# A change to a kernel

A Trainium2 kernel in raw Bass. Each change is traced through the code before it is run; then its result is given, and at the end why.

## The inputs

From the reference program:

~~~python
kernel_name = 'mk_xattn_seq_d1_seqx_r2_015b94'
~~~

The reference program's inputs, by name, type and shape:

~~~text
x: float32 [2, 2048, 640]
ctx_2048: float32 [2, 77, 1024]
L0_xattn_Wq: float32 [640, 640]
L0_xattn_Wk: float32 [640, 1024]
L0_xattn_Wv: float32 [640, 1024]
L0_xattn_Wk_ip: float32 [640, 1024]
L0_xattn_Wv_ip: float32 [640, 1024]
L0_xattn_Wo: float32 [640, 640]
L0_xattn_bo: float32 [640]
~~~

## The kernel

This version passes the check below. Parts that the changes do not touch are left out, as marked.

~~~python
import numpy as np
from contextlib import ExitStack
import concourse.bass as bass
from concourse import mybir
F32 = mybir.dt.float32
F32R = mybir.dt.float32r
F16 = mybir.dt.float16
ALU = mybir.AluOpType
ACT = mybir.ActivationFunctionType
AX_X = mybir.AxisListType.X
HEADS = 20
P = 128
TB = 512
def xattn_kernel(nc, x, ctx, wq, wk, wv, wo, bo, out):
    NB, _, G, _ = x.shape
    C = G * P
    HG = HEADS // G
    D = C // HEADS
    CC = ctx.shape[1]
    BL = ctx.shape[2]
    B = 2
    L = BL // B
    BPB = NB // B
    NU = NB * G
    TT = TB // P
    SCALE = float(D) ** -0.5
    TINY = 1e-30
    WARM_UP = 8
    RS = 3
    KR = 3 * D + 1
    def exists(t):
        return not isinstance(t, int) or 0 <= t < NB
    def shift(t, g, n):
        return t + (g + n) // G, (g + n) % G
    def nth(t, g):
        return t * G + g
    def slot_uses(t, g):
        return t * len(range(g % RS, G, RS)) + g // RS + 1
    def slot_before(t, g):
        back = next(n for n in range(1, 2 * G) if (g - n) % G % RS == g % RS)
        return shift(t, g, -back)
    def out_tiles(t, g):
        if isinstance(t, int):
            if (t, g) == (NB - 1, G - 2):
                return [(NB - 2, G - 3), (NB - 2, G - 2)]
            if (t, g) == (NB - 1, G - 1):
                return [(NB - 2, G - 1)]
            if t >= NB or (t, g) < (1, 1):
                return []
        return [(t - 1, g - 1) if g >= 1 else (t - 2, G - 1)]
    def filling(t, g):
        return isinstance(t, int) and t * G + g <= G
    def value_group(t, g):
        return (nth(t, g) + 1,) if isinstance(t, int) and -1 <= nth(t, g) < G - 1 else ()
    def query_group(t, g):
        return (nth(t, g) + 3,) if isinstance(t, int) and -2 <= nth(t, g) < G - 3 else ()
    def wo_chunks(t, g):
        return {0: (0, 1), G - 1: ()}.get(g, (g + 1,)) if isinstance(t, int) and t == 0 else ()
    def is_last(t):
        return isinstance(t, int) and t == NB - 1
    def x_split_at(t, g):
        if g != 3 or (isinstance(t, int) and not 1 <= t < NB - 1):
            return None
        return t + 1
    def attn_split_at(t, g):
        if isinstance(t, int) and (t, g) == (NB - 1, G - 1):
            return NB - 1, (0, 1, 2)
        if isinstance(t, int) and t == NB:
            return NB - 1, (3, 4) if g == 0 else ()
        return (t - 1, range(G)) if g == 0 and exists(t - 1) else (t, ())
    def run(engine, step, first, end):
        for g in (G - 2, G - 1):
            step(-1, g)
        for t in range(first):
            for g in range(G):
                step(t, g)
        with engine.Fori(first, end) as t:
            for g in range(G):
                step(t, g)
        for t in range(end, NB):
            for g in range(G):
                step(t, g)
        step(NB, 0)
    LOOP = (2, NB - 2)
    LOOP_PE = (BPB + 1, NB - 1)
    DVE_CHUNKS, POOL_CHUNKS = (1, 3), (0, 2, 4)
    DVE_HEADS, POOL_HEADS = (0,), (1, 2, 3)
    with ExitStack() as stack:
        def sb(name, shape, dt, into=stack):
            return into.enter_context(nc.sbuf_tensor(name, shape, dt))
        def sem(name):
            return stack.enter_context(nc.semaphore(name))
        def sems(name, n):
            return [sem(f"{name}{i}") for i in range(n)]
        wq_hi = sb("wq_hi", [P, G, C], F32R)
        with ExitStack() as start_up:
            wq_sb = sb("wq_sb", [P, G, C], F32, start_up)
        wq_lo = sb("wq_lo", [P, G, C], F32R)
        wo_hi = sb("wo_hi", [P, G, C], F32R)
        with ExitStack() as start_up:
            wo_sb = sb("wo_sb", [P, G, C], F32, start_up)
        wo_lo = sb("wo_lo", [P, G, C], F32R)
        k_packed = sb("k_packed", [P, HG, G, BL], F32R)
        head_mask = sb("head_mask", [P, HG], F32)
        k_diag = sb("k_diag", [P, G, B, HG * L], F32R)
        v_hi = sb("v_hi", [L, B, C], F16)
        v_lo = sb("v_lo", [L, B, C], F16)
        v_scale = sb("v_scale", [P, G], F32)
        v_inv = sb("v_inv", [P, G], F32)
        bias = sb("bias", [P, G], F32)
        ident = sb("ident", [P, P], F32)
        ones = sb("ones", [L, D], F16)
        x_f = sb("x_f", [P, G, TB], F32)
# ... lines 114 to 128 left out
        rden = sb("rden", [P, TB], F32)
        attn = sb("attn", [P, G, TB], F32)
        with ExitStack() as start_up:
            wv_sb = sb("wv_sb", [P, G, CC * P], F32, start_up)
            ctx_sb = sb("ctx_sb", [P, CC, BL], F32, start_up)
            vT = sb("vT", [P, BL], F32, start_up)
        attn_hi = sb("attn_hi", [P, G, TB], F32R)
        attn_lo = sb("attn_lo", [P, G, TB], F32R)
        x_res = sb("x_res", [P, RS, TB], F32)
        out_sb = sb("out_sb", [P, RS, TB], F32)
        def bank(name):
            return stack.enter_context(nc.psum_tensor(name, [P, 512], F32))
        ps_q, ps_o, ps_pv, ps_den = bank("ps_q"), bank("ps_o"), bank("ps_pv"), bank("ps_den")
        ps_s = [bank("ps_s0"), bank("ps_s1")]
        ps_m = [bank("ps_m0"), bank("ps_m1")]
        ps_mT = ps_m[0][0:HG * TT, 512 - P:512]
        ps_k = [ps_s[0], ps_s[1], ps_pv, ps_den, ps_o]
        ps_v, ps_vt = ps_o[:, 0:BL], ps_o[0:L, 512 - B * P:512]
        ps_last = [ps_q, ps_m[0], ps_m[1], ps_o, ps_s[0]]
        def out_bank(t, k):
            if is_last(t):
                return ps_last[k]
            return ps_q if isinstance(t, int) and (t, k) == (NB - 2, G - 2) else ps_o
        bias_in, ctx_in = sem("bias_in"), sems("ctx_in", CC // 2)
        wq_in, wo_in, x_in = sems("wq_in", G), sems("wo_in", G), sems("x_in", G)
        wk_in, wv_in = sems("wk_in", CC), sems("wv_in", G)
        kpack_in = sem("kpack_in")
        wq_hi_done, wq_lo_done = sem("wq_hi_done"), sem("wq_lo_done")
        wo_hi_done, wo_lo_done = sem("wo_hi_done"), sem("wo_lo_done")
        warm_ready = sem("warm_ready")
        zero_done, ident_done, mask_done, const_done = sem("zero_done"), sem("ident_done"), sem("mask_done"), sem("const_done")
        kproj_done, khi_done, klo_done, diag_done = sem("kproj_done"), sem("khi_done"), sem("klo_done"), sem("diag_done")
        vproj_done, vscale_done, vT_done = sem("vproj_done"), sem("vscale_done"), sem("vT_done")
        vtr_done, vhi_done, vlo_done = sem("vtr_done"), sem("vhi_done"), sem("vlo_done")
        xhi_done, xlo_dve, xlo_pool = sem("xhi_done"), sem("xlo_dve"), sem("xlo_pool")
        q_chunks, qhi_done, qlo_done = sem("q_chunks"), sem("qhi_done"), sem("qlo_done")
        pack_in = sems("pack_in", RS)
        PACK = 16 * (3 + 1)
# ... lines 167 to 170 left out
        rden_done, norm_done = sem("rden_done"), sem("norm_done")
        ahi_done, alo_dve, alo_pool = sem("ahi_done"), sem("alo_dve"), sem("alo_pool")
        o_chunks, outs_done = sem("o_chunks"), sem("outs_done")
        res_in, out_in = sems("res_in", RS), sems("out_in", RS)
# ... lines 175 to 177 left out
        def _(sp):
            def load_x(t, chunks):
                for c in chunks:
                    if exists(t - 1):
                        sp.wait_ge(q_chunks, G * nth(t - 1, 0) + c + 1)
                    sp.dma_start(x_f[:, c, :], x[t, :, c, :]).then_inc(x_in[c], 16)
# ... lines 184 to 198 left out
            def load_max(t, g):
                sp.wait_ge(mT_copied, nth(t, g) + 1)
                sp.dma_start(q_packed[3 * D:KR, g % RS, :, :].bitcast(F32).rearrange("o i (a c) -> o (i a) c", c=P),
                             mxT[:, g % RS, :].bitcast(F32)).then_inc(pack_in[g % RS], 16)
# ... lines 203 to 208 left out
            def step(t, g):
                if exists(shift(t, g, 1)[0]):
                    load_max(*shift(t, g, 1))
                xt = t + 2 if g == G - 1 else t + 1
                if exists(xt) and not (isinstance(xt, int) and xt == 0):
                    early = isinstance(xt, int) and xt == 1
                    load_x(xt, ({G - 1: (0, 1), 0: (2, 3), 1: (4,)} if early else
                                {G - 1: (0,), 0: (1,), 1: (2,), 2: (3, 4)}).get(g, ()))
                for c in wo_chunks(t, g):
                    sp.dma_start(wo_sb[:, c, :], wo[:, c, :]).then_inc(wo_in[c], 16)
                if exists(shift(t, g, 2)[0]):
                    pack_q(*shift(t, g, 2))
            run(sp, step, *LOOP)
        @block.gpsimd
        def _(pool):
            nc.gpsimd.memset(ident[:, :], 0.0).then_inc(zero_done, 1)
            pool.wait_ge(zero_done, 1)
            nc.gpsimd.affine_select(out=ident[:, :], in_=ident[:, :], compare_op=ALU.not_equal, fill=1.0,
                                    base=0, pattern=[[-1, P]], channel_multiplier=1).then_inc(ident_done, 1)
            pool.wait_ge(ident_done, 1)
            nc.gpsimd.memset(k_packed[3 * D:KR, :, :, :].bitcast(F32), -1.0).then_inc(const_done, 1)
            pool.wait_ge(const_done, 1)
            nc.gpsimd.memset(ones[:, :], 1.0).then_inc(const_done, 1)
            def x_low(t, chunks):
                for c in chunks:
                    pool.wait_ge(xhi_done, G * t + c + 1)
                    nc.gpsimd.tensor_tensor(x_lo[:, c, :], x_f[:, c, :], x_hi[:, c, :].bitcast(F32),
                                            ALU.subtract).then_inc(xlo_pool, 1)
            def p_low(t, g, i):
                pool.wait_ge(phi_done, HG * nth(t, g) + i + 1)
                pool.wait_ge(pf_done, HG * nth(t, g) + i + 1)
                if exists(shift(t, g, -1)[0]):
                    pool.wait_ge(pv_done, nth(t, g))
                nc.gpsimd.tensor_tensor(p_lo[:, i, :], p_f[:, i, :], p_hi[:, i, :],
                                        ALU.subtract).then_inc(plo_pool, 1)
            def attn_low(t, chunks):
                for c in chunks:
                    pool.wait_ge(ahi_done, G * t + c + 1)
                    nc.gpsimd.tensor_tensor(attn_lo[:, c, :], attn[:, c, :], attn_hi[:, c, :].bitcast(F32),
                                            ALU.subtract).then_inc(alo_pool, 1)
            x_low(0, POOL_CHUNKS)
            def wo_low(c):
                pool.wait_ge(wo_hi_done, c + 1)
                nc.gpsimd.tensor_tensor(wo_lo[:, c, :], wo_sb[:, c, :], wo_hi[:, c, :].bitcast(F32),
                                        ALU.subtract).then_inc(wo_lo_done, 1)
            def step(t, g):
                xt, (at, chunks) = x_split_at(t, g), attn_split_at(t, g)
                mine = [c for c in POOL_CHUNKS if c in chunks]
                if xt is not None:
                    x_low(xt, POOL_CHUNKS[:2])
                if exists(t):
                    p_low(t, g, 1)
                if xt is not None:
                    x_low(xt, POOL_CHUNKS[2:])
                attn_low(at, mine[:1])
                if exists(t):
                    p_low(t, g, 2)
                    p_low(t, g, 3)
                attn_low(at, mine[1:])
                if isinstance(t, int) and (t, g) == (0, 2):
                    x_low(1, POOL_CHUNKS)
                for c in wo_chunks(*shift(t, g, -1)):
                    wo_low(c)
            run(pool, step, *LOOP)
        @block.scalar
        def _(act):
            def x_high(t, chunks):
                for c in chunks:
                    act.wait_ge(x_in[c], 16 * (t + 1))
                    if exists(t - 1):
                        act.wait_ge(q_chunks, G * nth(t - 1, G - 1) + c + 1)
                    nc.scalar.copy(x_hi[:, c, :], x_f[:, c, :]).then_inc(xhi_done, 1)
            def start_k():
                for g in range(G):
                    act.wait_ge(kproj_done, g + 1)
                    nc.scalar.copy(k_hi[:, g, :], ps_k[g][:, 0:BL]).then_inc(khi_done, 1)
            def diagonal_k(b, heads):
                act.wait_ge(mask_done, 1)
                act.wait_ge(khi_done, G)
                for i in heads:
                    nc.scalar.mul(k_diag[:, :, b, L * i:L * (i + 1)],
                                  k_hi[:, :, L * b:L * (b + 1)].bitcast(F32),
                                  head_mask[:, i:i + 1]).then_inc(diag_done, 1)
            def w_high(w_in, w_sb, w_hi, done, chunks):
                for c in chunks:
                    act.wait_ge(w_in[c], 16)
                    nc.scalar.copy(w_hi[:, c, :], w_sb[:, c, :]).then_inc(done, 1)
            def v_high(g):
                act.wait_ge(vtr_done, B * (g + 1))
                nc.scalar.copy(v_hi[:, :, P * g:P * (g + 1)],
                               ps_vt.rearrange("l (b c) -> l b c", b=B)).then_inc(vhi_done, 1)
            def q_high(t, g):
                act.wait_ge(q_chunks, G * (nth(t, g) + 1))
                if exists(slot_before(t, g)[0]):
                    act.wait_ge(s_done, HG * (nth(*slot_before(t, g)) + 1))
                nc.scalar.copy(q_hi[:, g % RS, :], ps_q[:, :]).then_inc(qhi_done, 1)
            def attn_high(t, chunks):
                for c in chunks:
                    act.wait_ge(norm_done, G * t + c + 1)
                    if exists(t - 1):
                        act.wait_ge(o_chunks, G * nth(t - 1, G - 1) + c + 1)
                    nc.scalar.copy(attn_hi[:, c, :], attn[:, c, :]).then_inc(ahi_done, 1)
            def exponentials(t, g, i):
                act.wait_ge(s_done, HG * nth(t, g) + i + 1)
                if exists(shift(t, g, -1)[0]):
                    if i in DVE_HEADS:
                        act.wait_ge(plo_dve, len(DVE_HEADS) * (nth(t, g) - 1) + DVE_HEADS.index(i) + 1)
                    else:
                        act.wait_ge(plo_pool, len(POOL_HEADS) * (nth(t, g) - 1) + POOL_HEADS.index(i) + 1)
                nc.scalar.activation(p_f[:, i, :], ps_s[i % 2][0:L, :], ACT.Exp,
                                     scale=SCALE).then_inc(pf_done, 1)
                if exists(shift(t, g, -1)[0]):
                    act.wait_ge(pv_done, nth(t, g))
                nc.scalar.activation(p_hi[:, i, :], ps_s[i % 2][0:L, :], ACT.Exp,
                                     scale=SCALE).then_inc(phi_done, 1)
            def copy_max(t, g):
                act.wait_ge(mT_done, nth(t, g) + 1)
                if exists(slot_before(t, g)[0]):
                    act.wait_ge(s_done, HG * (nth(*slot_before(t, g)) + 1))
                nc.scalar.copy(mxT[:, g % RS, :], ps_mT).then_inc(mT_copied, 1)
            def load_residual(t, k):
                if is_last(t):
                    return
                if exists(slot_before(t, k)[0]):
                    act.wait_ge(outs_done, nth(*slot_before(t, k)) + 1)
                act.dma_start(x_res[:, k % RS, :], x[t, :, k, :]).then_inc(res_in[k % RS], 16)
            def store(t, k):
                act.wait_ge(outs_done, nth(t, k) + 1)
                if is_last(t):
                    act.dma_start(out[t, k], x_f[:, k, :]).then_inc(last_in, 16)
                    return
                act.dma_start(out[t, k], out_sb[:, k % RS, :]).then_inc(out_in[k % RS], 16)
            w_high(wq_in, wq_sb, wq_hi, wq_hi_done, (0,))
            x_high(0, range(G))
            start_k()
            diagonal_k(0, range(HG))
            def step(t, g):
                xt, (at, chunks) = x_split_at(t, g), attn_split_at(t, g)
                if xt is not None:
                    x_high(xt, range(0, 3))
                if exists(t):
                    exponentials(t, g, 0)
                    exponentials(t, g, 1)
                for tile in out_tiles(*shift(t, g, -1)):
                    store(*tile)
                if xt is not None:
                    x_high(xt, range(3, G))
                attn_high(at, [c for c in (0, 1) if c in chunks])
                if exists(t):
                    exponentials(t, g, 2)
                for v in value_group(t, g):
                    v_high(v)
                if exists(shift(t, g, 1)[0]):
                    copy_max(*shift(t, g, 1))
                if exists(t):
                    exponentials(t, g, 3)
                attn_high(at, [c for c in (2, 3) if c in chunks])
                for tile in out_tiles(*shift(t, g, 1)):
                    load_residual(*tile)
                attn_high(at, [c for c in (4,) if c in chunks])
                if exists(shift(t, g, 2)[0]):
                    q_high(*shift(t, g, 2))
                if isinstance(t, int) and (t, g) == (0, 2):
                    x_high(1, range(G))
                w_high(wq_in, wq_sb, wq_hi, wq_hi_done, query_group(t, g))
                if isinstance(t, int) and t == 0 and g <= 1:
                    diagonal_k(1, range(HG // 2 * g, HG // 2 * (g + 1)))
                w_high(wo_in, wo_sb, wo_hi, wo_hi_done, wo_chunks(*shift(t, g, -1)))
            run(act, step, *LOOP)
            for k in range(G):
                store(NB - 1, k)
            for i in range(RS):
                act.wait_ge(out_in[i], 16 * (NB - 1) * len(range(i, G, RS)))
            act.wait_ge(last_in, 16 * G)
        @block.vector
        def _(dve):
            def start_k():
                for g in range(G):
                    dve.wait_ge(khi_done, g + 1)
                    nc.vector.tensor_tensor(k_lo[:, g, :], ps_k[g][:, 0:BL], k_hi[:, g, :].bitcast(F32),
                                            ALU.subtract).then_inc(klo_done, 1)
            def wq_low(chunks):
                for c in chunks:
                    dve.wait_ge(wq_hi_done, c + 1)
                    nc.vector.tensor_tensor(wq_lo[:, c, :], wq_sb[:, c, :],
                                            wq_hi[:, c, :].bitcast(F32), ALU.subtract).then_inc(wq_lo_done, 1)
            def scale_v(g):
                dve.wait_ge(vproj_done, g + 1)
                nc.vector.tensor_reduce(v_scale[:, g:g + 1], ps_v, AX_X, ALU.max,
                                        apply_absolute_value=True).then_inc(vscale_done, 1)
                dve.wait_ge(vscale_done, 3 * g + 1)
                nc.vector.tensor_scalar(v_scale[:, g:g + 1], v_scale[:, g:g + 1], TINY, None,
                                        ALU.max).then_inc(vscale_done, 1)
                dve.wait_ge(vscale_done, 3 * g + 2)
                nc.vector.reciprocal(v_inv[:, g:g + 1], v_scale[:, g:g + 1]).then_inc(vscale_done, 1)
                dve.wait_ge(vscale_done, 3 * g + 3)
                nc.vector.tensor_scalar(vT[:, :], ps_v, v_inv[:, g:g + 1], None, ALU.mult).then_inc(vT_done, 1)
            def v_low(g):
                dve.wait_ge(vhi_done, g + 1)
                nc.vector.tensor_tensor(v_lo[:, :, P * g:P * (g + 1)], ps_vt.rearrange("l (b c) -> l b c", b=B),
                                        v_hi[:, :, P * g:P * (g + 1)], ALU.subtract).then_inc(vlo_done, 1)
            def x_low(t, chunks):
                for c in chunks:
                    dve.wait_ge(xhi_done, G * t + c + 1)
                    nc.vector.tensor_tensor(x_lo[:, c, :], x_f[:, c, :], x_hi[:, c, :].bitcast(F32),
                                            ALU.subtract).then_inc(xlo_dve, 1)
            def q_low(t, g):
                dve.wait_ge(qhi_done, nth(t, g) + 1)
                nc.vector.tensor_tensor(q_lo[:, g % RS, :], ps_q[:, :], q_hi[:, g % RS, :].bitcast(F32),
                                        ALU.subtract).then_inc(qlo_done, 1)
            def reduce_max(t, g, tt):
                dve.wait_ge(ms_done, TT * nth(t, g) + tt + 1)
                if exists(slot_before(t, g)[0]):
                    dve.wait_ge(mT_done, nth(*slot_before(t, g)) + 1)
                nc.vector.tensor_reduce(mx[:, g % RS, :, tt],
                                        ps_m[tt % 2][:, 0:HG * L].rearrange("p (h k) -> p h k", k=L),
                                        AX_X, ALU.max).then_inc(max_done, 1)
            def p_low(t, g, i):
                dve.wait_ge(phi_done, HG * nth(t, g) + i + 1)
                dve.wait_ge(pf_done, HG * nth(t, g) + i + 1)
                nc.vector.tensor_tensor(p_lo[:, i, :], p_f[:, i, :], p_hi[:, i, :],
                                        ALU.subtract).then_inc(plo_dve, 1)
            def invert_den(t, g):
                dve.wait_ge(pv_done, nth(t, g) + 1)
                nc.vector.transpose(rden[:, :], ps_den[:, :]).then_inc(den_done, 1)
                dve.wait_ge(den_done, nth(t, g) + 1)
                nc.vector.reciprocal(rden_t[:, :], rden[:, 0:TB:D]).then_inc(inv_done, 1)
                dve.wait_ge(inv_done, nth(t, g) + 1)
                nc.vector.transpose(rden[:, :], rden_t[:, :].unsqueeze(2).to_broadcast([P, TB // D, D])
                                    ).then_inc(rden_done, 1)
            def normalise(t, g):
                dve.wait_ge(rden_done, nth(t, g) + 1)
                if exists(t - 1):
                    if g in DVE_CHUNKS:
                        dve.wait_ge(alo_dve, len(DVE_CHUNKS) * (t - 1) + DVE_CHUNKS.index(g) + 1)
                    else:
                        dve.wait_ge(alo_pool, len(POOL_CHUNKS) * (t - 1) + POOL_CHUNKS.index(g) + 1)
                nc.vector.scalar_tensor_tensor(attn[:, g, :], ps_pv[:, :], v_scale[:, g:g + 1], rden[:, :],
                                               ALU.mult, ALU.mult).then_inc(norm_done, 1)
            def attn_low(t, c):
                dve.wait_ge(ahi_done, G * t + c + 1)
                nc.vector.tensor_tensor(attn_lo[:, c, :], attn[:, c, :], attn_hi[:, c, :].bitcast(F32),
                                        ALU.subtract).then_inc(alo_dve, 1)
            def finish_out(t, k):
                if is_last(t):
                    dve.wait_ge(last_done, k + 1)
                    nc.vector.scalar_tensor_tensor(x_f[:, k, :], out_bank(t, k)[:, :], bias[:, k:k + 1],
                                                   x_f[:, k, :], ALU.add, ALU.add).then_inc(outs_done, 1)
                    return
                dve.wait_ge(o_chunks, G * (nth(t, k) + 1))
                dve.wait_ge(res_in[k % RS], 16 * slot_uses(t, k))
                if exists(slot_before(t, k)[0]):
                    dve.wait_ge(out_in[k % RS], 16 * slot_uses(*slot_before(t, k)))
                nc.vector.scalar_tensor_tensor(out_sb[:, k % RS, :], out_bank(t, k)[:, :], bias[:, k:k + 1],
                                               x_res[:, k % RS, :], ALU.add, ALU.add).then_inc(outs_done, 1)
            nc.vector.memset(v_hi[:, 0, 0:TB], 1.0).then_inc(warm_ready, 1)
            dve.wait_ge(ident_done, 1)
            nc.vector.tensor_reduce(head_mask[:, :], ident[:, :].rearrange("p (d i) -> p i d", i=HG),
                                    AX_X, ALU.max).then_inc(mask_done, 1)
            wq_low((0,))
            x_low(0, DVE_CHUNKS)
            start_k()
            dve.wait_ge(bias_in, 16)
            def step(t, g):
                xt, (at, chunks) = x_split_at(t, g), attn_split_at(t, g)
                last_t, last_g = shift(t, g, -1)
                if isinstance(t, int) and t == NB:
                    attn_low(at, 3)
                if xt is not None:
                    x_low(xt, DVE_CHUNKS[:1])
                for v in value_group(t, g):
                    scale_v(v)
                if exists(shift(t, g, 1)[0]):
                    reduce_max(*shift(t, g, 1), 0)
                    reduce_max(*shift(t, g, 1), 1)
                if exists(t):
                    p_low(t, g, 0)
                if exists(shift(t, g, 1)[0]):
                    reduce_max(*shift(t, g, 1), 2)
                    reduce_max(*shift(t, g, 1), 3)
                if xt is not None:
                    x_low(xt, DVE_CHUNKS[1:])
                for v in value_group(t, g):
                    v_low(v)
                if exists(last_t):
                    invert_den(last_t, last_g)
                    normalise(last_t, last_g)
                for tile in out_tiles(t, g):
                    finish_out(*tile)
                if 1 in chunks:
                    attn_low(at, 1)
                if exists(shift(t, g, 2)[0]):
                    q_low(*shift(t, g, 2))
                if 1 in chunks and 3 in chunks:
                    attn_low(at, 3)
                wq_low(query_group(t, g))
                if isinstance(t, int) and (t, g) == (0, 2):
                    x_low(1, DVE_CHUNKS)
            run(dve, step, *LOOP)
            for k in range(G):
                finish_out(NB - 1, k)
        @block.tensor
        def _(pe):
            def warm_up():
                pe.wait_ge(warm_ready, 1)
                for _ in range(WARM_UP):
                    nc.tensor.matmul(ps_q[:, :], v_hi[:, 0, 0:P], v_hi[:, 0, 0:TB], start=True, stop=True)
            def start_k():
                for c in range(CC):
                    pe.wait_ge(ctx_in[c // 2], 16)
                    pe.wait_ge(wk_in[c], 16)
                    for g in range(G):
                        last = nc.tensor.matmul(ps_k[g][:, 0:BL], wk_sb[:, c, P * g:P * (g + 1)], ctx_sb[:, c, :],
                                                start=(c == 0), stop=(c == CC - 1))
                        if c == CC - 1:
                            last.then_inc(kproj_done, 1)
            def project_v(g):
                if g == 0:
                    pe.wait_ge(klo_done, G)
                else:
                    pe.wait_ge(vlo_done, g)
                pe.wait_ge(wv_in[g], 16)
                for c in range(CC):
                    last = nc.tensor.matmul(ps_v, wv_sb[:, g, P * c:P * (c + 1)], ctx_sb[:, c, :],
                                            start=(c == 0), stop=(c == CC - 1))
                last.then_inc(vproj_done, 1)
            def transpose_v(g):
                pe.wait_ge(ident_done, 1)
                pe.wait_ge(vT_done, g + 1)
                for b in range(B):
                    nc.tensor.transpose(ps_vt[:, P * b:P * (b + 1)], vT[:, L * b:L * (b + 1)],
                                        ident[:, :]).then_inc(vtr_done, 1)
            def project(ps, w_hi, w_lo, a_hi, a_lo, k, chunks, ready, done):
# ... lines 542 to 547 left out
            def wait_chunk(hi, lo_dve, lo_pool, t, c):
                pe.wait_ge(hi, G * t + c + 1)
                if c in DVE_CHUNKS:
                    pe.wait_ge(lo_dve, len(DVE_CHUNKS) * t + DVE_CHUNKS.index(c) + 1)
                else:
                    pe.wait_ge(lo_pool, len(POOL_CHUNKS) * t + POOL_CHUNKS.index(c) + 1)
            def project_q(t, g, chunks):
                def ready(c):
                    if isinstance(t, int) and t == 0 and c == 0:
                        pe.wait_ge(wq_hi_done, g + 1)
                        pe.wait_ge(wq_lo_done, g + 1)
                    if g == 0:
                        wait_chunk(xhi_done, xlo_dve, xlo_pool, t, c)
# ... lines 561 to 573 left out
            def transpose_max(t, g):
                pe.wait_ge(max_done, TT * (nth(t, g) + 1))
                nc.tensor.transpose(ps_mT, mx[:, g % RS, :, :].rearrange("p i t -> p (i t)"),
                                    ident[:, :]).then_inc(mT_done, 1)
            def scores(t, g, i, b):
                if i == 0:
                    pe.wait_ge(pack_in[g % RS], PACK * slot_uses(t, g))
                if i >= 2 or exists(shift(t, g, -1)[0]):
                    pe.wait_ge(phi_done, HG * nth(t, g) + i - 1)
                nc.tensor.matmul(ps_s[i % 2][0:L, :], k_packed[0:KR, i, g, L * b:L * (b + 1)],
                                 q_packed[0:KR, g % RS, i, :], start=True, stop=True).then_inc(s_done, 1)
            def values(t, g, b):
                def attend(v, p, **flags):
                    for i in range(HG):
                        nc.tensor.matmul(ps_pv[D * i:D * (i + 1), :], v[:, b, P * g + D * i:P * g + D * (i + 1)],
                                         p[:, i, :], tile_position=(0, D * i), **flags)
                def add_up(p, **flags):
                    for i in range(HG):
                        last = nc.tensor.matmul(ps_den[D * i:D * (i + 1), :], ones[:, :], p[:, i, :],
                                                tile_position=(0, D * i), **flags)
                    return last
                pe.wait_ge(phi_done, HG * (nth(t, g) + 1))
                if exists(shift(t, g, -1)[0]):
                    pe.wait_ge(norm_done, nth(t, g))
                attend(v_hi, p_hi, start=True, stop=False)
                attend(v_lo, p_hi, start=False, stop=False)
                add_up(p_hi, start=True, stop=False)
                pe.wait_ge(plo_dve, len(DVE_HEADS) * (nth(t, g) + 1))
                pe.wait_ge(plo_pool, len(POOL_HEADS) * (nth(t, g) + 1))
                attend(v_hi, p_lo, start=False, stop=True)
                add_up(p_lo, start=False, stop=True).then_inc(pv_done, 1)
            def project_out(t, k, chunks):
                def ready(c):
                    if k == 0:
                        wait_chunk(ahi_done, alo_dve, alo_pool, t, c)
                if chunks[0] == 0 and out_bank(t, k) is ps_q:
                    pe.wait_ge(qlo_done, NU)
                elif chunks[0] == 0 and exists(shift(t, k, -1)[0]):
                    pe.wait_ge(outs_done, nth(t, k))
                project(out_bank(t, k), wo_hi, wo_lo, attn_hi, attn_lo, k, chunks, ready, o_chunks)
            def last_tiles(c):
                wait_chunk(ahi_done, alo_dve, alo_pool, NB - 1, c)
                for k in range(G):
                    if c == 0 and k == 0:
                        pe.wait_ge(outs_done, nth(NB - 2, G - 1))
                    if c == 0 and k == 1:
                        pe.wait_ge(max_done, TT * NU)
                        pe.wait_ge(mT_copied, NU)
                    if c == 0 and k == 3:
                        pe.wait_ge(outs_done, nth(NB - 1, 0))
                    if c == 0 and k == 4:
                        pe.wait_ge(phi_done, HG * NU)
# ... lines 626 to 632 left out
            def batch(t):
                return t // BPB if isinstance(t, int) else B - 1
            def fill(t, g):
                max_t, max_g = shift(t, g, 1)
                last_t, last_g = shift(t, g, -1)
                query = shift(t, g, 2)
                if (t, g) == (-1, G - 2):
                    project_q(*query, range(G))
                    return
                if (t, g) == (-1, G - 1):
                    pe.wait_ge(diag_done, HG)
                    pe.wait_ge(klo_done, G)
                for v in value_group(t, g):
                    project_v(v)
                if value_group(t, g):
                    max_scores(max_t, max_g, 0, batch(max_t))
                    max_scores(max_t, max_g, 1, batch(max_t))
                if (t, g) == (0, 0):
                    pe.wait_ge(kpack_in, 16 * 3)
                    pe.wait_ge(const_done, 2)
                if exists(t):
                    scores(t, g, 0, batch(t))
                    scores(t, g, 1, batch(t))
                if exists(last_t):
                    pe.wait_ge(vlo_done, nth(t, g))
                    values(last_t, last_g, batch(last_t))
                if not value_group(t, g):
                    max_scores(max_t, max_g, 0, batch(max_t))
                    max_scores(max_t, max_g, 1, batch(max_t))
                project_q(*query, (0,))
                max_scores(max_t, max_g, 2, batch(max_t))
                max_scores(max_t, max_g, 3, batch(max_t))
                if exists(t):
                    scores(t, g, 2, batch(t))
                for v in value_group(t, g):
                    transpose_v(v)
                if exists(t):
                    scores(t, g, 3, batch(t))
                before = 2 if value_group(t, g) else 1
                project_q(*query, range(1, before))
                transpose_max(max_t, max_g)
                project_q(*query, range(before, G))
            def step(t, g):
                max_t, max_g = shift(t, g, 1)
                last_t, last_g = shift(t, g, -1)
                tiles = out_tiles(t, g)
                if filling(t, g):
                    fill(t, g)
                    return
                if isinstance(t, int) and (t, g) == (1, 1):
                    pe.wait_ge(wo_hi_done, G)
                    pe.wait_ge(wo_lo_done, G)
                    pe.wait_ge(diag_done, HG * B)
                values(last_t, last_g, batch(last_t))
                if exists(t):
                    scores(t, g, 0, batch(t))
                    scores(t, g, 1, batch(t))
                if exists(max_t):
                    max_scores(max_t, max_g, 0, batch(max_t))
                    max_scores(max_t, max_g, 1, batch(max_t))
                if tiles:
                    project_out(*tiles[0], (0, 1))
                if exists(max_t):
                    max_scores(max_t, max_g, 2, batch(max_t))
                    max_scores(max_t, max_g, 3, batch(max_t))
                if exists(t):
                    scores(t, g, 2, batch(t))
                if tiles:
                    project_out(*tiles[0], (2, 3))
                if exists(t):
                    scores(t, g, 3, batch(t))
                if exists(max_t):
                    transpose_max(max_t, max_g)
                if tiles:
                    project_out(*tiles[0], (4,))
                if exists(shift(t, g, 2)[0]):
                    project_q(*shift(t, g, 2), range(G))
                for tile in tiles[1:]:
                    project_out(*tile, range(G))
                if isinstance(t, int) and (t, g) == (NB - 1, G - 1):
                    last_tiles(0)
                if isinstance(t, int) and t == NB:
                    for c in range(1, G):
                        last_tiles(c)
            run(pe, step, *LOOP_PE)
def kernel(x, ctx_2048, L0_xattn_Wq, L0_xattn_Wk, L0_xattn_Wv, L0_xattn_Wk_ip, L0_xattn_Wv_ip, L0_xattn_Wo,
# ... lines 719 to 721 left out
    Bn, S, C = x.shape
    _, L, CC = ctx_2048.shape
    G = C // P
    NB = Bn * S // TB
    def w_layout(w):
        w = np.asarray(w)
        return np.ascontiguousarray(w.reshape(w.shape[0], -1, P).transpose(2, 1, 0))
    def heads_inside(w):
        w = np.asarray(w)
        return w.reshape(G, P * HEADS // C, C // HEADS, -1).transpose(0, 2, 1, 3).reshape(w.shape)
    def by_group(w):
        w = w_layout(w)
        return np.ascontiguousarray(w.reshape(P, -1, G, P).transpose(0, 2, 1, 3).reshape(P, G, -1))
# ... lines 735 to 744 left out
    aps = [nc.dram_tensor(f"in_{n}", a.shape, mybir.dt.from_np(a.dtype), kind="ExternalInput").ap()
           for n, a in arrays.items()]
    out = nc.dram_tensor("out", (NB, G, P, TB), F32, kind="ExternalOutput").ap()
# ... lines 748 to 752 left out
~~~

## The check

Each version is built for the chip and then run in the instruction-level simulator with its race detector on. The run must end, and the outputs must be finite and agree with the reference within bounds. A version can fail by a data race, a semaphore race, a deadlock, NaN or inf, wrong values, a read of memory that it has not written, or a refusal by the build. The simulator fills memory that was never written with NaN and refuses most reads of bytes that still belong to an earlier tile.

## Change 1, to the kernel above

~~~diff
--- before.py
+++ after.py
@@ -25,6 +25,8 @@
     TT = TB // P
     SCALE = float(D) ** -0.5
     TINY = 1e-30
+    ATTN_UP = 2.0 ** 12
+    WO_UP = 2.0 ** 15
     WARM_UP = 8
     RS = 3
     KR = 3 * D + 1
@@ -55,7 +57,9 @@
     def query_group(t, g):
         return (nth(t, g) + 3,) if isinstance(t, int) and -2 <= nth(t, g) < G - 3 else ()
     def wo_chunks(t, g):
-        return {0: (0, 1), G - 1: ()}.get(g, (g + 1,)) if isinstance(t, int) and t == 0 else ()
+        return {0: (0, 1), 1: (2, 3), 2: (4,)}.get(g, ()) if isinstance(t, int) and t == 0 else ()
+    def wo_splits(t, g):
+        return isinstance(t, int) and (t, g) == (0, G - 1)
     def is_last(t):
         return isinstance(t, int) and t == NB - 1
     def x_split_at(t, g):
@@ -96,10 +100,17 @@
         with ExitStack() as start_up:
             wq_sb = sb("wq_sb", [P, G, C], F32, start_up)
         wq_lo = sb("wq_lo", [P, G, C], F32R)
-        wo_hi = sb("wo_hi", [P, G, C], F32R)
-        with ExitStack() as start_up:
-            wo_sb = sb("wo_sb", [P, G, C], F32, start_up)
-        wo_lo = sb("wo_lo", [P, G, C], F32R)
+        wo_sb = sb("wo_sb", [P, G, C], F32)
+        wo_hi = sb("wo_hi", [P, G, C], F16)
+        wo_lo = sb("wo_lo", [P, G, C], F16)
+        wo_abs = sb("wo_abs", [P, G, G], F32)
+        wo_top = sb("wo_top", [P, G], F32)
+        wo_row = sb("wo_row", [P, 1], F32)
+        wo_sum = sb("wo_sum", [P, 1], F32)
+        wo_inv = sb("wo_inv", [P, 1], F32)
+        wo_scale = sb("wo_scale", [P, G], F32)
+        out_scale = sb("out_scale", [P, 1], F32)
+        all_ones = sb("all_ones", [P, P], F32)
         k_packed = sb("k_packed", [P, HG, G, BL], F32R)
         head_mask = sb("head_mask", [P, HG], F32)
         k_diag = sb("k_diag", [P, G, B, HG * L], F32R)
@@ -132,8 +143,8 @@
             wv_sb = sb("wv_sb", [P, G, CC * P], F32, start_up)
             ctx_sb = sb("ctx_sb", [P, CC, BL], F32, start_up)
             vT = sb("vT", [P, BL], F32, start_up)
-        attn_hi = sb("attn_hi", [P, G, TB], F32R)
-        attn_lo = sb("attn_lo", [P, G, TB], F32R)
+        attn_hi = sb("attn_hi", [P, G, TB], F16)
+        attn_lo = sb("attn_lo", [P, G, TB], F16)
         x_res = sb("x_res", [P, RS, TB], F32)
         out_sb = sb("out_sb", [P, RS, TB], F32)
         def bank(name):
@@ -144,6 +155,7 @@
         ps_mT = ps_m[0][0:HG * TT, 512 - P:512]
         ps_k = [ps_s[0], ps_s[1], ps_pv, ps_den, ps_o]
         ps_v, ps_vt = ps_o[:, 0:BL], ps_o[0:L, 512 - B * P:512]
+        ps_sum = ps_o[:, BL:BL + 1]
         ps_last = [ps_q, ps_m[0], ps_m[1], ps_o, ps_s[0]]
         def out_bank(t, k):
             if is_last(t):
@@ -155,6 +167,9 @@
         kpack_in = sem("kpack_in")
         wq_hi_done, wq_lo_done = sem("wq_hi_done"), sem("wq_lo_done")
         wo_hi_done, wo_lo_done = sem("wo_hi_done"), sem("wo_lo_done")
+        wo_abs_done, wo_top_done, wo_row_done = sem("wo_abs_done"), sem("wo_top_done"), sem("wo_row_done")
+        wo_summed, wo_inv_done, wo_scaled = sem("wo_summed"), sem("wo_inv_done"), sem("wo_scaled")
+        ones_done, res_done, last_biased = sem("ones_done"), sem("res_done"), sem("last_biased")
         warm_ready = sem("warm_ready")
         zero_done, ident_done, mask_done, const_done = sem("zero_done"), sem("ident_done"), sem("mask_done"), sem("const_done")
         kproj_done, khi_done, klo_done, diag_done = sem("kproj_done"), sem("khi_done"), sem("klo_done"), sem("diag_done")
@@ -228,7 +243,8 @@
             pool.wait_ge(ident_done, 1)
             nc.gpsimd.memset(k_packed[3 * D:KR, :, :, :].bitcast(F32), -1.0).then_inc(const_done, 1)
             pool.wait_ge(const_done, 1)
-            nc.gpsimd.memset(ones[:, :], 1.0).then_inc(const_done, 1)
+            nc.gpsimd.memset(ones[:, :], 1.0 / ATTN_UP).then_inc(const_done, 1)
+            nc.gpsimd.memset(all_ones[:, :], 1.0).then_inc(ones_done, 1)
             def x_low(t, chunks):
                 for c in chunks:
                     pool.wait_ge(xhi_done, G * t + c + 1)
@@ -244,13 +260,9 @@
             def attn_low(t, chunks):
                 for c in chunks:
                     pool.wait_ge(ahi_done, G * t + c + 1)
-                    nc.gpsimd.tensor_tensor(attn_lo[:, c, :], attn[:, c, :], attn_hi[:, c, :].bitcast(F32),
+                    nc.gpsimd.tensor_tensor(attn_lo[:, c, :], attn[:, c, :], attn_hi[:, c, :],
                                             ALU.subtract).then_inc(alo_pool, 1)
             x_low(0, POOL_CHUNKS)
-            def wo_low(c):
-                pool.wait_ge(wo_hi_done, c + 1)
-                nc.gpsimd.tensor_tensor(wo_lo[:, c, :], wo_sb[:, c, :], wo_hi[:, c, :].bitcast(F32),
-                                        ALU.subtract).then_inc(wo_lo_done, 1)
             def step(t, g):
                 xt, (at, chunks) = x_split_at(t, g), attn_split_at(t, g)
                 mine = [c for c in POOL_CHUNKS if c in chunks]
@@ -267,8 +279,6 @@
                 attn_low(at, mine[1:])
                 if isinstance(t, int) and (t, g) == (0, 2):
                     x_low(1, POOL_CHUNKS)
-                for c in wo_chunks(*shift(t, g, -1)):
-                    wo_low(c)
             run(pool, step, *LOOP)
         @block.scalar
         def _(act):
@@ -293,6 +303,11 @@
                 for c in chunks:
                     act.wait_ge(w_in[c], 16)
                     nc.scalar.copy(w_hi[:, c, :], w_sb[:, c, :]).then_inc(done, 1)
+            def wo_high(c):
+                cols = slice(P * c, P * (c + 1))
+                if c == 0:
+                    act.wait_ge(wo_scaled, 1)
+                nc.scalar.mul(wo_hi[:, :, cols], wo_sb[:, :, cols], wo_scale[:, c:c + 1]).then_inc(wo_hi_done, 1)
             def v_high(g):
                 act.wait_ge(vtr_done, B * (g + 1))
                 nc.scalar.copy(v_hi[:, :, P * g:P * (g + 1)],
@@ -332,12 +347,20 @@
                 if exists(slot_before(t, k)[0]):
                     act.wait_ge(outs_done, nth(*slot_before(t, k)) + 1)
                 act.dma_start(x_res[:, k % RS, :], x[t, :, k, :]).then_inc(res_in[k % RS], 16)
+            def add_bias(t, k):
+                act.wait_ge(res_in[k % RS], 16 * slot_uses(t, k))
+                nc.scalar.add(x_res[:, k % RS, :], x_res[:, k % RS, :], bias[:, k:k + 1]).then_inc(res_done, 1)
+            def add_last_bias(k):
+                act.wait_ge(xlo_dve, len(DVE_CHUNKS) * NB)
+                act.wait_ge(xlo_pool, len(POOL_CHUNKS) * NB)
+                nc.scalar.add(x_f[:, k, :], x_f[:, k, :], bias[:, k:k + 1]).then_inc(last_biased, 1)
             def store(t, k):
                 act.wait_ge(outs_done, nth(t, k) + 1)
                 if is_last(t):
                     act.dma_start(out[t, k], x_f[:, k, :]).then_inc(last_in, 16)
                     return
                 act.dma_start(out[t, k], out_sb[:, k % RS, :]).then_inc(out_in[k % RS], 16)
+            act.wait_ge(bias_in, 16)
             w_high(wq_in, wq_sb, wq_hi, wq_hi_done, (0,))
             x_high(0, range(G))
             start_k()
@@ -348,7 +371,14 @@
                     x_high(xt, range(0, 3))
                 if exists(t):
                     exponentials(t, g, 0)
+                for tile in out_tiles(t, g):
+                    add_bias(*tile)
+                if is_last(t):
+                    add_last_bias(g)
+                if exists(t):
                     exponentials(t, g, 1)
+                for c in (0, 1) if wo_splits(t, g) else ():
+                    wo_high(c)
                 for tile in out_tiles(*shift(t, g, -1)):
                     store(*tile)
                 if xt is not None:
@@ -358,10 +388,14 @@
                     exponentials(t, g, 2)
                 for v in value_group(t, g):
                     v_high(v)
+                for c in (2,) if wo_splits(t, g) else ():
+                    wo_high(c)
                 if exists(shift(t, g, 1)[0]):
                     copy_max(*shift(t, g, 1))
                 if exists(t):
                     exponentials(t, g, 3)
+                for c in (3, 4) if wo_splits(t, g) else ():
+                    wo_high(c)
                 attn_high(at, [c for c in (2, 3) if c in chunks])
                 for tile in out_tiles(*shift(t, g, 1)):
                     load_residual(*tile)
@@ -373,7 +407,6 @@
                 w_high(wq_in, wq_sb, wq_hi, wq_hi_done, query_group(t, g))
                 if isinstance(t, int) and t == 0 and g <= 1:
                     diagonal_k(1, range(HG // 2 * g, HG // 2 * (g + 1)))
-                w_high(wo_in, wo_sb, wo_hi, wo_hi_done, wo_chunks(*shift(t, g, -1)))
             run(act, step, *LOOP)
             for k in range(G):
                 store(NB - 1, k)
@@ -403,6 +436,33 @@
                 nc.vector.reciprocal(v_inv[:, g:g + 1], v_scale[:, g:g + 1]).then_inc(vscale_done, 1)
                 dve.wait_ge(vscale_done, 3 * g + 3)
                 nc.vector.tensor_scalar(vT[:, :], ps_v, v_inv[:, g:g + 1], None, ALU.mult).then_inc(vT_done, 1)
+            def wo_largest(c):
+                dve.wait_ge(wo_in[c], 16)
+                nc.vector.tensor_reduce(wo_abs[:, :, c], wo_sb[:, c, :].rearrange("p (c m) -> p c m", m=P),
+                                        AX_X, ALU.max, apply_absolute_value=True).then_inc(wo_abs_done, 1)
+            def wo_rows():
+                dve.wait_ge(wo_abs_done, G)
+                nc.vector.tensor_reduce(wo_top[:, :], wo_abs[:, :, :], AX_X, ALU.max).then_inc(wo_top_done, 1)
+                dve.wait_ge(wo_top_done, 1)
+                nc.vector.tensor_tensor(wo_top[:, :], wo_top[:, :], v_scale[:, :], ALU.mult).then_inc(wo_top_done, 1)
+                dve.wait_ge(wo_top_done, 2)
+                nc.vector.tensor_reduce(wo_row[:, :], wo_top[:, :], AX_X, ALU.max).then_inc(wo_row_done, 1)
+            def wo_scales():
+                dve.wait_ge(wo_summed, 1)
+                nc.vector.tensor_scalar(wo_sum[:, :], ps_sum, TINY, None, ALU.max).then_inc(wo_inv_done, 1)
+                dve.wait_ge(wo_inv_done, 1)
+                nc.vector.reciprocal(wo_inv[:, :], wo_sum[:, :]).then_inc(wo_inv_done, 1)
+                nc.vector.tensor_scalar(out_scale[:, :], wo_sum[:, :], 1.0 / (WO_UP * ATTN_UP), None,
+                                        ALU.mult).then_inc(wo_inv_done, 1)
+                dve.wait_ge(wo_inv_done, 3)
+                nc.vector.tensor_scalar(wo_scale[:, :], v_scale[:, :], wo_inv[:, :], WO_UP,
+                                        ALU.mult, ALU.mult).then_inc(wo_scaled, 1)
+                dve.wait_ge(wo_scaled, 1)
+            def wo_low(c):
+                cols = slice(P * c, P * (c + 1))
+                dve.wait_ge(wo_hi_done, c + 1)
+                nc.vector.scalar_tensor_tensor(wo_lo[:, :, cols], wo_sb[:, :, cols], wo_scale[:, c:c + 1],
+                                               wo_hi[:, :, cols], ALU.mult, ALU.subtract).then_inc(wo_lo_done, 1)
             def v_low(g):
                 dve.wait_ge(vhi_done, g + 1)
                 nc.vector.tensor_tensor(v_lo[:, :, P * g:P * (g + 1)], ps_vt.rearrange("l (b c) -> l b c", b=B),
@@ -443,24 +503,24 @@
                         dve.wait_ge(alo_dve, len(DVE_CHUNKS) * (t - 1) + DVE_CHUNKS.index(g) + 1)
                     else:
                         dve.wait_ge(alo_pool, len(POOL_CHUNKS) * (t - 1) + POOL_CHUNKS.index(g) + 1)
-                nc.vector.scalar_tensor_tensor(attn[:, g, :], ps_pv[:, :], v_scale[:, g:g + 1], rden[:, :],
-                                               ALU.mult, ALU.mult).then_inc(norm_done, 1)
+                nc.vector.tensor_tensor(attn[:, g, :], ps_pv[:, :], rden[:, :], ALU.mult).then_inc(norm_done, 1)
             def attn_low(t, c):
                 dve.wait_ge(ahi_done, G * t + c + 1)
-                nc.vector.tensor_tensor(attn_lo[:, c, :], attn[:, c, :], attn_hi[:, c, :].bitcast(F32),
+                nc.vector.tensor_tensor(attn_lo[:, c, :], attn[:, c, :], attn_hi[:, c, :],
                                         ALU.subtract).then_inc(alo_dve, 1)
             def finish_out(t, k):
                 if is_last(t):
                     dve.wait_ge(last_done, k + 1)
-                    nc.vector.scalar_tensor_tensor(x_f[:, k, :], out_bank(t, k)[:, :], bias[:, k:k + 1],
-                                                   x_f[:, k, :], ALU.add, ALU.add).then_inc(outs_done, 1)
+                    dve.wait_ge(last_biased, k + 1)
+                    nc.vector.scalar_tensor_tensor(x_f[:, k, :], out_bank(t, k)[:, :], out_scale[:, 0:1],
+                                                   x_f[:, k, :], ALU.mult, ALU.add).then_inc(outs_done, 1)
                     return
                 dve.wait_ge(o_chunks, G * (nth(t, k) + 1))
-                dve.wait_ge(res_in[k % RS], 16 * slot_uses(t, k))
+                dve.wait_ge(res_done, nth(t, k) + 1)
                 if exists(slot_before(t, k)[0]):
                     dve.wait_ge(out_in[k % RS], 16 * slot_uses(*slot_before(t, k)))
-                nc.vector.scalar_tensor_tensor(out_sb[:, k % RS, :], out_bank(t, k)[:, :], bias[:, k:k + 1],
-                                               x_res[:, k % RS, :], ALU.add, ALU.add).then_inc(outs_done, 1)
+                nc.vector.scalar_tensor_tensor(out_sb[:, k % RS, :], out_bank(t, k)[:, :], out_scale[:, 0:1],
+                                               x_res[:, k % RS, :], ALU.mult, ALU.add).then_inc(outs_done, 1)
             nc.vector.memset(v_hi[:, 0, 0:TB], 1.0).then_inc(warm_ready, 1)
             dve.wait_ge(ident_done, 1)
             nc.vector.tensor_reduce(head_mask[:, :], ident[:, :].rearrange("p (d i) -> p i d", i=HG),
@@ -468,7 +528,6 @@
             wq_low((0,))
             x_low(0, DVE_CHUNKS)
             start_k()
-            dve.wait_ge(bias_in, 16)
             def step(t, g):
                 xt, (at, chunks) = x_split_at(t, g), attn_split_at(t, g)
                 last_t, last_g = shift(t, g, -1)
@@ -478,6 +537,8 @@
                     x_low(xt, DVE_CHUNKS[:1])
                 for v in value_group(t, g):
                     scale_v(v)
+                if wo_splits(t, g):
+                    wo_scales()
                 if exists(shift(t, g, 1)[0]):
                     reduce_max(*shift(t, g, 1), 0)
                     reduce_max(*shift(t, g, 1), 1)
@@ -502,6 +563,13 @@
                 if 1 in chunks and 3 in chunks:
                     attn_low(at, 3)
                 wq_low(query_group(t, g))
+                for c in wo_chunks(*shift(t, g, -1)):
+                    wo_largest(c)
+                if wo_splits(*shift(t, g, 1)):
+                    wo_rows()
+                if wo_splits(t, g):
+                    for c in range(G):
+                        wo_low(c)
                 if isinstance(t, int) and (t, g) == (0, 2):
                     x_low(1, DVE_CHUNKS)
             run(dve, step, *LOOP)
@@ -532,6 +600,11 @@
                     last = nc.tensor.matmul(ps_v, wv_sb[:, g, P * c:P * (c + 1)], ctx_sb[:, c, :],
                                             start=(c == 0), stop=(c == CC - 1))
                 last.then_inc(vproj_done, 1)
+            def sum_wo():
+                pe.wait_ge(ones_done, 1)
+                pe.wait_ge(wo_row_done, 1)
+                pe.wait_ge(vlo_done, G)
+                nc.tensor.matmul(ps_sum, all_ones[:, :], wo_row[:, :], start=True, stop=True).then_inc(wo_summed, 1)
             def transpose_v(g):
                 pe.wait_ge(ident_done, 1)
                 pe.wait_ge(vT_done, g + 1)
@@ -604,6 +677,9 @@
                 add_up(p_lo, start=False, stop=True).then_inc(pv_done, 1)
             def project_out(t, k, chunks):
                 def ready(c):
+                    if isinstance(t, int) and (t, k) == (0, 0):
+                        pe.wait_ge(wo_hi_done, c + 1)
+                        pe.wait_ge(wo_lo_done, c + 1)
                     if k == 0:
                         wait_chunk(ahi_done, alo_dve, alo_pool, t, c)
                 if chunks[0] == 0 and out_bank(t, k) is ps_q:
@@ -653,6 +729,8 @@
                 if exists(t):
                     scores(t, g, 0, batch(t))
                     scores(t, g, 1, batch(t))
+                if wo_splits(t, g):
+                    sum_wo()
                 if exists(last_t):
                     pe.wait_ge(vlo_done, nth(t, g))
                     values(last_t, last_g, batch(last_t))
@@ -680,8 +758,6 @@
                     fill(t, g)
                     return
                 if isinstance(t, int) and (t, g) == (1, 1):
-                    pe.wait_ge(wo_hi_done, G)
-                    pe.wait_ge(wo_lo_done, G)
                     pe.wait_ge(diag_done, HG * B)
                 values(last_t, last_g, batch(last_t))
                 if exists(t):
~~~

### Trace

1. The diff in order.
   - Constants `ATTN_UP` = 2^12 and `WO_UP` = 2^15.
   - `wo_chunks` becomes steps (0,0): 0,1; (0,1): 2,3; (0,2): 4. `wo_splits` is true only at (0,4).
   - `wo_sb` gets its own bytes; `wo_hi`, `wo_lo`, `attn_hi`, `attn_lo` become F16; nine small tensors and `all_ones` are added.
   - `ps_sum` is one column of `ps_o`; nine semaphores are added.
   - Pool: `ones` holds 2^-12, `all_ones` is set, `wo_low` leaves.
   - ACT: `wo_high`, `add_bias`, `add_last_bias`, and a first wait on `bias_in`.
   - DVE: `wo_largest`, `wo_rows`, `wo_scales`, `wo_low`; new `normalise` and `finish_out`.
   - PE: `sum_wo`; the wo waits move from (1,1) into `project_out`.

2. Space, with G=5, C=640, TB=512. Formerly `wo_hi` 12800 B plus `wo_sb`/`wo_lo` sharing 12800 B; now 12800+6400+6400, the same 25600 B. The small tensors add under 1 KiB. `attn_hi`/`attn_lo` shrink, but they sit in the released `wv_sb` scope, whose end now sets the peak. Lines 114 to 128 are left out, so no total can be formed.

3. Which bytes do the tensors after that scope now cover? Counted from the start of `wv_sb`, `attn_hi` takes 0..5120, `attn_lo` 5120..10240, `x_res` 10240..16384, `out_sb` 16384..22528. With CC at 8, `wv_sb` group g starts at 4096g. Could the `x_res` DMA land while PE still reads `wv_sb`? The first `load_residual` is ACT step (1,0). ACT ran `v_high(4)` in (0,3) behind `act.wait_ge(vtr_done, B * (g + 1))`, and PE issues those transposes after `project_v(4)`; the Trainium skill says matmuls complete in program order. `attn_hi`, `attn_lo` and `out_sb` are written still later, behind `norm_done`, `ahi_done` and `res_done`. Ordered.

4. `wo_sb`: SP writes, and `wo_largest` waits `wo_in[c]`. DVE runs chunks 0,1 at (0,1), 2,3 at (0,2), 4 at (0,3), then `wo_rows` in that same step, since `wo_splits(*shift(t, g, 1))` holds at (0,3). `wo_abs_done` reaches 5 there. Is `v_scale` complete by then? `value_group(0,3)` gives group 4, so `scale_v(4)` ran earlier in the step, and its `vscale_done` waits covered the write. ACT's `wo_high` reads `wo_sb` with no `wo_in` wait of its own, but `wo_scaled` follows all five `wo_in` waits on DVE.

5. Same-engine hazards on DVE. The skill says the DRAIN after every DVE op does not make read-after-write safe. `wo_rows` waits `wo_abs_done` 5, then `wo_top_done` 1 and 2. `wo_scales` waits `wo_summed`, `wo_inv_done` 1, then 3 (reciprocal and `out_scale` being increments 2 and 3), then `wo_scaled` 1. Three is the full count, so no partial set meets it. Every dependent read has a wait.

6. `ps_sum = ps_o[:, BL:BL + 1]`. `start=True` clears written-bits for the bank; does any live group or reader share it? `ps_v` and `ps_vt` live there. `sum_wo` waits `vlo_done` G=5, and `v_low(4)` waits `vhi_done` 5, so ACT and DVE have both finished. The next `ps_o` write is `project_out(0,0)` at (1,1), which has no `outs_done` wait because `exists(-1)` is false. Could it overrun DVE's read of `ps_sum`? Its `ready` waits `wo_hi_done` 1, which follows `wo_scaled`, which follows that read. `project` is left out, though `project_q` depends on the same `ready(c)` hook. Ordered.

7. Deadlock at (0,4). PE: `scores` 0 and 1, `sum_wo`, `values(0,3)`. `sum_wo` needs `wo_row_done` and `vlo_done` 5, both from DVE step (0,3), which needs PE only through `fill(0,3)`. DVE (0,4) opens with `wo_scales`, needing `sum_wo`, which comes before any `max_scores` result DVE must reduce. ACT: exponentials 0 and 1 (the second waits `pv_done` 4, from `values(0,3)`), then `wo_high` 0,1. DVE's `wo_low` comes after `q_low(1,1)`, which needs ACT's `q_high` at the end of ACT's step, after all five `wo_high`. No cycle.

8. PE waits. The removed pair at (1,1) was `wo_hi_done` and `wo_lo_done`; now (0,0) waits c+1 for c = 0..4 across its three calls. `wo_high(c)` fills column block c for all k, so c+1 is right provided contraction blocks are columns. `wq_hi_done` g+1 in `project_q` shows the first index is the output group for that shared routine, which agrees. Later tiles follow on the same queue.

9. `add_bias`: waits `res_in`, writes `x_res` in place, bumps `res_done`. `finish_out` waits `res_done` nth+1. Trips: (1,1) gives (0,0), count 1; middle trips go one by one; (NB-1,3) gives tiles (NB-2,2) and (NB-2,3); (NB-1,4) gives (NB-2,4). Consecutive. The refill waits `outs_done` of the slot's former tile, which comes after the add.

10. `add_last_bias`: writes `x_f[:, g, :]` at (NB-1,g). Readers of the last batch are `x_high` and both `x_low`. `xlo_dve` 2·NB and `xlo_pool` 3·NB are exactly the totals, and each `x_low` follows its `xhi_done`. No later `load_x` exists, since t stops at NB-1. `finish_out` waits `last_biased` k+1.

11. `act.wait_ge(bias_in, 16)` is now ACT's first instruction. Could the bias DMA sit behind an SP wait on ACT's work, such as a k-pack copy after `khi_done`? DVE formerly waited only after `start_k`, so the old place does not prove an early issue. The issuing lines are among SP's left-out ones; nothing printed shows such a cycle, so it stays an open risk.

12. Values. `rden` = 4096/den and `v` is normalised to at most 1, so attn is at most about 4096. `wo_scale` = `v_scale`·2^15/`wo_sum`, and `wo_sum` sums row maxima of |wo|·`v_scale`, so |wo_hi| ≤ 2^15, below F16's limit. `out_scale` = `wo_sum`/2^27 undoes both, and `v_scale` dropped from `normalise` is in wo by contraction partition and chunk. 2^-12 is exact in F16. `wo_lo` and `attn_lo` hold the remainders, some 22 bits together. `TINY` guards zero.

13. Legality. Pool touches only SBUF. `scalar.mul` with a [P,1] operand already occurs in `diagonal_k`; `scalar.add` takes its operand as the ACTIVATE bias, which the skill allows per partition. DVE operations have at most one PSUM tensor. Both `project_out` operands are F16. `all_ones` is F32, set on Pool, with PE waiting `ones_done`. `const_done` still totals 2.

14. Weighing. The riskiest new access is `ps_sum` inside `ps_o`, closed by `pe.wait_ge(vlo_done, G)` before and `wo_hi_done` after. The early `bias_in` wait is the main unseen risk, as a hang. No fault follows from the printed lines, so a pass is forecast.

Verdict before the run: it passes the check (chance of passing: 82 in 100).

### Result

The version passed the check. It also gave the right result on a Trainium2 chip.

## Why change 1 passed

A near version deadlocked:

~~~text
DeadlockException: Deadlock detected!
simulate(): machine quiescent with 13 timeline(s) still parked — deadlock:
  Core 0: DVE waits for an instruction of its own.
  The program has branches, so an instruction said to be still to come may never run.
  Core 0: DVE is stuck at I-2218 (TensorReduce, kernel.py:445): wo_abs_done (Sem138) is 4 and must be >= 5. DVE I-2257 (TensorReduce, kernel.py:441) would add 1, but comes 22 instructions after this wait, on the same engine.
[cut]
~~~

From that version to this one:

~~~diff
--- before.py
+++ after.py
@@ -58,5 +58,5 @@
         return (nth(t, g) + 3,) if isinstance(t, int) and -2 <= nth(t, g) < G - 3 else ()
     def wo_chunks(t, g):
-        return {0: (0, 1), G - 1: ()}.get(g, (g + 1,)) if isinstance(t, int) and t == 0 else ()
+        return {0: (0, 1), 1: (2, 3), 2: (4,)}.get(g, ()) if isinstance(t, int) and t == 0 else ()
     def wo_splits(t, g):
         return isinstance(t, int) and (t, g) == (0, G - 1)
~~~

The place that could most easily have broken is `dve.wait_ge(wo_abs_done, G)` in `wo_rows`. It needs five increments (G=5), and all five come from `wo_largest` on the same engine, DVE. The rule follows from the code and the message: a wait on an engine's own semaphore can be met only if that engine issues enough increments earlier in its own stream.

`wo_rows` runs in DVE step (0,3), because `wo_splits(*shift(t, g, 1))` is true there. `wo_largest` runs one step after the chunk's `wo_chunks` step. The new table `{0: (0, 1), 1: (2, 3), 2: (4,)}` therefore reduces chunks 0,1 at (0,1), 2,3 at (0,2) and 4 at (0,3). The `wo_largest` loop precedes `wo_rows` inside the step, so the count is 5 when the wait is reached.

The near version kept the old table, `(g + 1,)` after step 0: chunk 2 at (0,2), 3 at (0,3), 4 only at (0,4). At (0,3) the count is 2+1+1 = 4. The message says exactly this: `wo_abs_done` "is 4 and must be >= 5", with I-2257 adding the fifth 22 instructions after the wait at I-2218, on DVE itself. The table is the only line that differs.

The trace in hindsight. Step 4 decided it: it placed chunk 4 at (0,3), before `wo_rows`, and counted 5.

False: step 1's "nine small tensors and `all_ones`"; the diff adds seven besides `all_ones`. Step 3 says `attn_hi` is "written still later" than the first `load_residual`; in ACT step (1,0) the copies of chunks 0 to 3 come before it. They are still ordered by the earlier `vtr_done` wait. Step 7's "the second waits `pv_done` 4" is true but incomplete: `exponentials(0,4,0)` waits for it too, which closes no cycle.

Steps 2 and 3 guessed the peak and CC = 16; steps 6, 8 and 11 leaned on left-out `project` and SP lines. The pass settles that space sufficed, that the `bias_in` wait does not hang, and that the moved wo waits suffice in this run.

To carry over. When a change makes one engine wait for a full count that its own earlier instructions supply, list step by step when each increment is issued and check that the last one precedes the wait in that engine's stream.
